# Filler matmuls added to the TensorE start-up sequence to hold its clock up

A Trainium2 kernel in raw Bass, reviewed for correctness before it was run.

## The reference

~~~python
import numpy as np
import jax
import jax.numpy as jnp
def _softmax(x, axis=-1):
    return jax.nn.softmax(x, axis=axis)
def _gelu(x):
    return jax.nn.gelu(x, approximate=True)
def _silu(x):
    return jax.nn.silu(x)
def _sigmoid(x):
    return jax.nn.sigmoid(x)
def _layernorm(x, axis=-1, eps=1e-05):
    m = jnp.mean(x, axis=axis, keepdims=True)
    v = jnp.var(x, axis=axis, keepdims=True)
    return (x - m) / jnp.sqrt(v + eps)
def _scatter_add(tgt, idx, src, axis=0):
    return tgt.at[idx].add(src)
def _segment_sum(src, seg, n):
    return jax.ops.segment_sum(src, seg, n)
kernel_name = 'mk_adaln_attn_ffn_d1_seqx_r4_76762b'
def setup_inputs(seed: int=0):
    np.random.seed(seed)
    _w = jnp.asarray
    def _rec_inputs():
        import jax
        import jax.numpy as jnp
        _rk = jax.random.key(seed)
        x = -7.109e-05 + 0.9999 * jax.random.normal(jax.random.fold_in(_rk, 1), (32, 64, 1024), jnp.float32)
        _lenS = 64 - jax.random.randint(jax.random.fold_in(_rk, 7), (32,), 0, max(1, 64 // 4) + 1, jnp.int32)
        _lenS2 = 64 - jax.random.randint(jax.random.fold_in(_rk, 8), (32,), 0, max(1, 64 // 4) + 1, jnp.int32)
        itok_B_0_15 = jax.random.randint(jax.random.fold_in(_rk, 11), (32,), 0, 16, jnp.int32)
        condB_coeff = 0.00219231 + 0.0100837 * jax.random.normal(jax.random.fold_in(_rk, 12), (32,), jnp.float32)
        _validS = jnp.arange(64)[None, :] < _lenS[:, None]
        _validS2 = jnp.arange(64)[None, :] < _lenS2[:, None]
        _causal = jnp.tril(jnp.ones((64, 64), dtype=bool))
        mask_Bx4096x4096_ik1 = jnp.where(jnp.ones((32, 1024, 1024), dtype=bool), 1, 0).astype(jnp.int32)
        return (x, itok_B_0_15, condB_coeff, mask_Bx4096x4096_ik1)
    x, itok_B_0_15, condB_coeff, mask_Bx4096x4096_ik1 = _rec_inputs()
    def _L0_cond_setup():
        import jax, jax.numpy as jnp
        import numpy as np
        NUM_CONDITIONS = 16
        IN_CH = 64
        OUT_CH = 64
        B = 64
        T = 1024
        key = jax.random.key(seed)
        k_x, k_w, k_c = jax.random.split(key, 3)
        x = jax.random.normal(k_x, (B, IN_CH, T), dtype=jnp.float32)
        bound = float(np.sqrt(6.0 / IN_CH))
        weights = jax.random.uniform(k_w, (NUM_CONDITIONS, IN_CH, OUT_CH), dtype=jnp.float32, minval=-bound, maxval=bound)
        condition = jax.random.randint(k_c, (B,), 0, NUM_CONDITIONS, dtype=jnp.int64)
        return {'x': x, 'weights': weights, 'condition': condition}
    _L0_cond_all = _L0_cond_setup()
    _L0_cond_in = {k: v for k, v in _L0_cond_all.items() if k in ('weights',)}
    del _L0_cond_all
    def _L0_attn_setup():
        import jax, jax.numpy as jnp
        import numpy as np
        import math
        FACTOR = 1
        key = jax.random.key(seed)
        x = jax.random.normal(key, (8, 128, 1024), dtype=jnp.float32)
        return {'x': x}
    _L0_attn_all = _L0_attn_setup()
    _L0_attn_in = {k: v for k, v in _L0_attn_all.items() if k in ()}
    del _L0_attn_all
    def _L0_cond2_setup():
        import jax, jax.numpy as jnp
        import numpy as np
        B, S, D_IN, D_OUT = (4, 128, 1024, 1024)
        key = jax.random.key(seed)
        k1, k2, k3, k4, k5 = jax.random.split(key, 5)
        hidden_states = jax.random.normal(k1, (B, S, D_IN), dtype=jnp.float32)
        W = jax.random.normal(k2, (D_OUT, D_IN), dtype=jnp.float32) * 0.02
        b = jax.random.normal(k3, (D_OUT,), dtype=jnp.float32) * 0.02
        coeff = jax.random.normal(k4, (B,), dtype=jnp.float32) * 0.01
        mask = jax.random.randint(k5, (B, D_IN, D_OUT), 0, 2, dtype=jnp.int32)
        return {'hidden_states': hidden_states, 'W': W, 'b': b, 'coeff': coeff, 'mask': mask}
    _L0_cond2_all = _L0_cond2_setup()
    _L0_cond2_in = {k: v for k, v in _L0_cond2_all.items() if k in ('W', 'b')}
    del _L0_cond2_all
    def _L0_ffn_setup():
        import jax, jax.numpy as jnp
        import numpy as np
        IN_F = 1024
        OUT_F = 1024
        B, S = (4, 512)
        def _quantize_weight(w_float):
            w_amax = jnp.abs(w_float).max()
            scale = jnp.where(w_amax == 0, 1.0, w_amax / 127.0)
            w_int8 = jnp.clip(jnp.round(w_float / scale), -127, 127).astype(jnp.int8)
            low4_amax = jnp.abs(w_int8.astype(jnp.float32)).max()
            low4_scale = jnp.where(low4_amax == 0, 1.0, low4_amax / 7.0)
            w_low = jnp.clip(jnp.round(w_int8.astype(jnp.float32) / low4_scale), -7, 7).astype(jnp.int8)
            w_rec = jnp.round(w_low.astype(jnp.float32) * low4_scale).astype(jnp.int8)
            w_high = jnp.clip(w_int8.astype(jnp.int32) - w_rec.astype(jnp.int32), -7, 7).astype(jnp.int8)
            reg_b = (w_rec.astype(jnp.int32) + w_high.astype(jnp.int32)).astype(jnp.int8)
            return (reg_b, scale.astype(jnp.float32))
        key = jax.random.key(seed)
        k1, k2, k3 = jax.random.split(key, 3)
        w_float = jax.random.normal(k1, (OUT_F, IN_F), dtype=jnp.float32) * 0.02
        reg_b, w_scale = _quantize_weight(w_float)
        x = jax.random.normal(k2, (B, S, IN_F), dtype=jnp.float32)
        bias = jax.random.normal(k3, (OUT_F,), dtype=jnp.float32) * 0.01
        return {'x': x, 'w_int': reg_b, 'w_scale': w_scale, 'bias': bias}
    _L0_ffn_all = _L0_ffn_setup()
    _L0_ffn_in = {k: v for k, v in _L0_ffn_all.items() if k in ('w_int', 'w_scale', 'bias')}
    del _L0_ffn_all
    return {'x': x, 'itok_B_0_15': itok_B_0_15, 'condB_coeff': condB_coeff, 'mask_Bx4096x4096_ik1': mask_Bx4096x4096_ik1, 'L0_cond_weights': _L0_cond_in['weights'], 'L0_cond2_W': _L0_cond2_in['W'], 'L0_cond2_b': _L0_cond2_in['b'], 'L0_ffn_w_int': _L0_ffn_in['w_int'], 'L0_ffn_w_scale': _L0_ffn_in['w_scale'], 'L0_ffn_bias': _L0_ffn_in['bias']}
def reference(x, itok_B_0_15, condB_coeff, mask_Bx4096x4096_ik1, L0_cond_weights, L0_cond2_W, L0_cond2_b, L0_ffn_w_int, L0_ffn_w_scale, L0_ffn_bias):
    import jax
    import jax.numpy as jnp
    def _L0_cond_ref(x, weights, condition):
        import jax, jax.numpy as jnp
        import numpy as np
        NUM_CONDITIONS = 16
        IN_CH = 64
        OUT_CH = 64
        B = 64
        T = 1024
        W = weights[condition]
        return jnp.einsum('bct,bcd->bdt', x, W)
    def _L0_attn_ref(x):
        import jax, jax.numpy as jnp
        import numpy as np
        import math
        FACTOR = 1
        B, C, L = x.shape
        xh = x[:, None]
        f = jnp.fft.rfft(xh, axis=-1)
        corr = jnp.fft.irfft(f * jnp.conj(f), n=L, axis=-1)
        top_k = int(FACTOR * math.log(L))
        weights, delay = jax.lax.top_k(corr, top_k)
        tmp_corr = jax.nn.softmax(weights, axis=-1)
        init_index = jnp.arange(L)
        idx = (init_index[None, None, None, None, :] + delay[..., None]) % L
        pattern = jnp.take_along_axis(xh[:, :, :, None, :], idx, axis=-1)
        delays_agg = jnp.sum(pattern * tmp_corr[..., None], axis=-2)
        return delays_agg[:, 0]
    def _L0_cond2_ref(hidden_states, W, b, coeff, mask):
        import jax, jax.numpy as jnp
        import numpy as np
        B, S, D_IN, D_OUT = (4, 128, 1024, 1024)
        output = jnp.einsum('bsi,oi->bso', hidden_states, W) + b
        sign = (2 * mask - 1).astype(hidden_states.dtype)
        diff = jnp.einsum('bsi,bio->bso', hidden_states, sign)
        return output + diff * coeff[:, None, None]
    def _L0_ffn_ref(x, w_int, w_scale, bias):
        import jax, jax.numpy as jnp
        import numpy as np
        IN_F = 1024
        OUT_F = 1024
        B, S = (4, 512)
        def _quantize_weight(w_float):
            w_amax = jnp.abs(w_float).max()
            scale = jnp.where(w_amax == 0, 1.0, w_amax / 127.0)
            w_int8 = jnp.clip(jnp.round(w_float / scale), -127, 127).astype(jnp.int8)
            low4_amax = jnp.abs(w_int8.astype(jnp.float32)).max()
            low4_scale = jnp.where(low4_amax == 0, 1.0, low4_amax / 7.0)
            w_low = jnp.clip(jnp.round(w_int8.astype(jnp.float32) / low4_scale), -7, 7).astype(jnp.int8)
            w_rec = jnp.round(w_low.astype(jnp.float32) * low4_scale).astype(jnp.int8)
            w_high = jnp.clip(w_int8.astype(jnp.int32) - w_rec.astype(jnp.int32), -7, 7).astype(jnp.int8)
            reg_b = (w_rec.astype(jnp.int32) + w_high.astype(jnp.int32)).astype(jnp.int8)
            return (reg_b, scale.astype(jnp.float32))
        x_amax = jnp.abs(x).max()
        x_scale = jnp.where(x_amax == 0, jnp.float32(1.0), x_amax / 127.0)
        x_int8 = jnp.clip(jnp.round(x / x_scale), -127, 127).astype(jnp.int8)
        out_i32 = jnp.einsum('bsk,nk->bsn', x_int8.astype(jnp.int32), w_int.astype(jnp.int32))
        combined_scale = (x_scale * w_scale).astype(jnp.bfloat16)
        out = out_i32.astype(jnp.bfloat16) * combined_scale
        out = out + bias
        return out
    x = x + _L0_attn_ref(_L0_cond_ref(x, L0_cond_weights, itok_B_0_15))
    x = x + _L0_ffn_ref(_L0_cond2_ref(x, L0_cond2_W, L0_cond2_b, condB_coeff, mask_Bx4096x4096_ik1), L0_ffn_w_int, L0_ffn_w_scale, L0_ffn_bias)
    return x
_drawn_inputs = setup_inputs
def setup_inputs(seed=0):
    import zlib
    import numpy as np
    out = dict(_drawn_inputs(seed))
    spreads = {}
    factors = {'L0_cond2_b': 3.304, 'L0_ffn_bias': 8.0}
    for name, (base, spread) in spreads.items():
        noise = np.random.default_rng([zlib.crc32(name.encode()), seed]).standard_normal(out[name].shape)
        drawn = base * np.exp(spread * noise) if base else spread * noise
        out[name] = jnp.asarray(drawn.astype(out[name].dtype))
    for name, factor in factors.items():
        out[name] = (out[name] * factor).astype(out[name].dtype)
    return out
~~~

## The kernel before

This version passed the check below.

Parts that the change does not touch are left out, as marked.

~~~python
from contextlib import ExitStack
import numpy as np
import concourse.bass as bass
from concourse import mybir
F32 = mybir.dt.float32
F32R = mybir.dt.float32r
BF16 = mybir.dt.bfloat16
I32 = mybir.dt.int32
I8 = mybir.dt.int8
U32 = mybir.dt.uint32
ALU = mybir.AluOpType
ACT = mybir.ActivationFunctionType
AX = mybir.AxisListType
P = 128
B, C, L = 32, 64, 1024
PAIRS = B * C // P
HALF = L // 2
KC = L // P
QT = L // 4
TAU = QT + 2
TOPK = 6
NCOND = 16
MAGIC = 12582912.0
NB = 4
RING = 3 * NB
KEPT = PAIRS - 2
DVE_CONV, ACT_CONV = 5, 3
def transform_tables():
# ... lines 29 to 44 left out
    return (fwd.astype(np.float32), inv.transpose(1, 0, 2).copy().astype(np.float32), alt.astype(np.float32),
            np.eye(P, dtype=np.float32))
def wait(eng, sem, value):
    if not isinstance(value, int) or value > 0:
        eng.wait_ge(sem, value)
def adaln_attn_ffn(nc, x_in, itok, coeff, mask, cond_w, w2t, b2, wqt, w_scale, bias, t_fwd, t_inv, t_alt, t_eye, out):
    x_rows = x_in.rearrange("(n a) c t -> n (a c) t", a=2)
    out_rows = out.rearrange("(n a) c t -> n (a c) t", a=2)
    mask_units = mask.rearrange("b (u k p) o -> b u p k o", k=2, p=P)
    x1_dram = nc.dram_tensor("x1_scratch", (PAIRS, P, L), F32, kind="Internal").ap()
    h2_dram = nc.dram_tensor("h2_scratch", (PAIRS, P, KC, P), F32, kind="Internal").ap()
    with ExitStack() as ctx:
        place = {}
        def sb(name, shape, dt):
            place[name] = -(-nc.sbuf_base // 32) * 32
            return ctx.enter_context(nc.sbuf_tensor(name, shape, dt))
        def over(earlier, name, shape, dt):
            return nc.alloc_sbuf_tensor_at(name, shape, dt, offset=place[earlier])
        def ps(name, shape):
            return ctx.enter_context(nc.psum_tensor(name, shape, F32))
        def sem(name):
            return ctx.enter_context(nc.semaphore(name))
# ... lines 67 to 78 left out
        y = [sb(f"y{q}", [P, L], F32) for q in range(2)]
        fold = sb("fold", [P, 2, HALF], F32)
        fold_sum = sb("fold_sum", [P, 2, QT], F32)
        yt_hi, yt_lo = sb("yt_hi", [P, KC, P], F32R), sb("yt_lo", [P, KC, P], F32R)
        pt_hi, pt_lo = yt_hi[:, 0:4, :], yt_lo[:, 0:4, :]
        sq = sb("sq", [P, L], F32)
        ce = sb("ce", [P, TAU], F32)
        corr = sb("corr", [P, L], F32)
        top = sb("top", [P, 8], F32)
        neg_top = sb("neg_top", [P, 1], F32)
        expo = sb("expo", [P, 8], F32)
        exp_sum = sb("exp_sum", [P, 1], F32)
        off_top = sb("off_top", [P, 1], F32)
        need = sb("need", [P, 1], F32)
        flag = sb("flag", [1, 1], I32)
        prob = sb("prob", [P, 8], F32)
        lag = sb("lag", [P, 8], U32)
        bit_u = sb("bit_u", [P, 10, 8], U32)
        bit = sb("bit", [P, 10, 8], F32)
        bit_not = sb("bit_not", [P, 10, 8], F32)
        amax_cols = sb("amax_cols", [P, PAIRS], F32)
        xs = [sb(f"xs{q}", [P, KC, 4, C], F32R) for q in range(2)]
        xw = sb("xw", [P, KC, P], F32R)
        sign = sb("sign", [P, 4, L], F32R)
        h2 = sb("h2", [P, L], F32)
        h2t = sb("h2t", [P, KC, P], F32)
        att = ps("att", [P, 2, HALF])
        turn = [ps(f"turn{h}", [P, 4, P]) for h in range(2)]
        dif = ps("dif", [P, 2, HALF])
        lin = ps("lin", [P, 2, HALF])
        w_words = over("yt_hi", "w_words", [P, KC, L // 4], I32)
        w_i8 = w_words[:].bitcast(I8)
        w_bf = over("fwd_hi", "w_bf", [P, KC, L], BF16)
        back = over("mask_i", "back", [P, RING, 2, L], F32)
        rnd = over("xs0", "rnd", [P, 2, L], F32)
        q8 = over("fold", "q8", [P, 2, KC, P], BF16)
        acc = over("corr", "acc", [P, 2, L], BF16)
        scaled = over("sq", "scaled", [P, 2, L], BF16)
        res = over("sign", "res", [P, NB, L], F32)
        bias_row = x[0]
        prod = [att, dif]
        wsc, amax, amax_all, zero, rest, quot, xsc, inv_scale, both32, magic = (
            sb(n, [P, 1], F32) for n in ["wsc", "amax", "amax_all", "zero", "rest", "quot", "xsc", "inv_scale",
                                         "both32", "magic"])
        both = sb("both", [P, 1], BF16)
        def slot(h, j, which):
            if isinstance(h, int):
                return back[:, (NB * h + j) % RING, which, :]
            return back[:, bass.ds(NB * h + j, 1), which, :].rearrange("p a t -> p (a t)")
        def h2_of(h, j):
            if isinstance(h, int) and NB * h + j >= KEPT:
                return (x[1][:], h2t[:].rearrange("p k r -> p (k r)"))[NB * h + j - KEPT]
            return slot(h, j, 0)
        def x1_of(h, j):
            if isinstance(h, int) and NB * h + j >= KEPT:
                return y[NB * h + j - KEPT][:]
            return slot(h, j, 1)
        const_in = sem("const_in")
        eye_in = sem("eye_in")
        table_in = [sem(f"table_in{i}") for i in range(4)]
        w_in = [sem("w_in0"), sem("w_in1")]
        x_in = [sem("x_in0"), sem("x_in1")]
        cond_in = sem("cond_in")
        mask_in = [sem(f"mask_in{u}") for u in range(4)]
        x1_stored = [sem("x1_stored0"), sem("x1_stored1")]
        h2_stored = sem("h2_stored")
        started = sem("started")
        y_mm, yt_mm, f_mm, pt_mm, corr_mm, flag_mm, xt_mm = map(
            sem, ["y_mm", "yt_mm", "f_mm", "pt_mm", "corr_mm", "flag_mm", "xt_mm"])
        sign_used, lin_mm, ht_mm = map(sem, ["sign_used", "lin_mm", "ht_mm"])
        y_sb, yt_hi_sb, sq_sb, pt_hi_sb, exp_sb, xt_hi_sb = map(
            sem, ["y_sb", "yt_hi_sb", "sq_sb", "pt_hi_sb", "exp_sb", "xt_hi_sb"])
        act_sign, dif_sb, ht_sb, table_hi_sb, w_hi_sb = map(
            sem, ["act_sign", "dif_sb", "ht_sb", "table_hi_sb", "w_hi_sb"])
        yt_lo_sb, power_sb, pt_lo_sb, ce_sb, corr_sb, top_sb = map(
            sem, ["yt_lo_sb", "power_sb", "pt_lo_sb", "ce_sb", "corr_sb", "top_sb"])
        small_sb, need_sb, flag_sb, x1_sb, xt_lo_sb = map(
            sem, ["small_sb", "need_sb", "flag_sb", "x1_sb", "xt_lo_sb"])
        dve_sign, s_sb, h2_sb, amax_sb, table_lo_sb, w_lo_sb, general, first_folds = map(
            sem, ["dve_sign", "s_sb", "h2_sb", "amax_sb", "table_lo_sb", "w_lo_sb", "general", "first_folds"])
        pool_const, fold1_sb, fold2_sb, mirror_sb, xw_sb = map(
            sem, ["pool_const", "fold1_sb", "fold2_sb", "mirror_sb", "xw_sb"])
        wq_in, scale_in = sem("wq_in"), sem("scale_in")
        h2_back = [sem(f"h2_back{i}") for i in range(NB)]
        x1_back = [sem(f"x1_back{i}") for i in range(NB)]
        stored = [sem(f"stored{i}") for i in range(NB)]
        wq_act, wq_dve, amax_all_sb, amax_row_sb, sc_sb, magic_set, scales = map(
            sem, ["wq_act", "wq_dve", "amax_all_sb", "amax_row_sb", "sc_sb", "magic_set", "scales"])
        low_sb, rnd_sb, q_sb, mm_done, acc_sb, scaled_sb, xb_sb, res_sb = map(
            sem, ["low_sb", "rnd_sb", "q_sb", "mm_done", "acc_sb", "scaled_sb", "xb_sb", "res_sb"])
        w_stage = [over("sign", "w_stage0", [P, 4, L], F32), over("xs0", "w_stage1", [P, 4, L], F32)]
        staged = [(fwd_hi[:, 0:4, :], fwd_lo[:, 0:4, :], h2[:], t_fwd[:, 0:4, :]),
                  (fwd_hi[:, 4:8, :], fwd_lo[:, 4:8, :], h2t[:].rearrange("p k r -> p (k r)"), t_fwd[:, 4:8, :]),
                  (inv_hi[:, 0:3, :], inv_lo[:, 0:3, :], corr[:, 0:3 * TAU], t_inv[:, 0:3, :]),
                  (inv_hi[:, 3:4, :], inv_lo[:, 3:4, :], ce[:], t_inv[:, 3:4, :])]
        block = ctx.enter_context(nc.Block())
        def snapped(eng, value):
            if not isinstance(value, int):
                eng.compute_val(value)
            return value
        def keep_apart(eng):
            eng.wait_ge(started, 1)
        def rows_of(b):
            return slice(C * b, C * b + C)
        def iterations(eng, body, last=1):
            body(0, 0)
            body(0, 1)
            with eng.Fori(1, PAIRS // 2 - last) as h:
                body(h, 0)
                body(h, 1)
            for h in range(PAIRS // 2 - last, PAIRS // 2):
                body(h, 0)
                body(h, 1)
        def turns(eng, body):
            for j in range(NB):
                body(0, j)
            with eng.Fori(1, PAIRS // NB - 1) as h:
                for j in range(NB):
                    body(h, j)
            for j in range(NB):
                body(PAIRS // NB - 1, j)
        def exists(pair):
            return not isinstance(pair, int) or 0 <= pair < PAIRS
        def kept(pair):
            return isinstance(pair, int) and pair >= KEPT
        DVE_OF = {0: [0], 1: [2], 2: [4], 3: [6, 7]}
        ACT_OF = {0: [1], 1: [3], 2: [5], 3: []}
        DVE_COUNT = {0: 1, 2: 2, 4: 3, 6: 4, 7: 5}
        ACT_COUNT = {1: 1, 3: 2, 5: 3}
        def wait_sign(eng, b, chunk):
            if chunk in DVE_COUNT:
                eng.wait_ge(dve_sign, b * DVE_CONV + DVE_COUNT[chunk])
            else:
                eng.wait_ge(act_sign, b * ACT_CONV + ACT_COUNT[chunk])
        def unit_of(p, s):
            return 2 * p + s // 4, s % 4
        @block.sync
        def _(sp):
            def load_x(pair, h, q):
                wait(sp, x1_sb, pair - 1)
                sp.dma_start(x[q][:], x_rows[pair]).then_inc(x_in[q], 16)
            def load_cond(pair):
                for b in range(2):
                    v = sp.value_load(tok[0:1, bass.ds(2 * pair + b, 1)], min_val=0, max_val=NCOND - 1)
                    if b == 0:
                        wait(sp, y_mm, pair)
                    sp.dma_start(cond[rows_of(b), rows_of(b)], cond_w[v]).then_inc(cond_in, 16)
            def load_mask(b, u):
                sp.dma_start(mask_i[:, 2 * u:2 * u + 2, :], mask_units[b, u]).then_inc(mask_in[u], 16)
            sp.dma_start(tok[:], itok.rearrange("(a n) -> a n", a=1)).then_inc(const_in, 16)
            sp.dma_start(x[0][:], x_rows[0]).then_inc(x_in[0], 16)
            sp.dma_start(eye[:], t_eye).then_inc(eye_in, 16)
            sp.wait_ge(const_in, 16)
            sp.wait_ge(pool_const, 2)
            load_cond(0)
            for i, (_, _, stage, table) in enumerate(staged):
                if i == 2:
                    sp.dma_start(x[1][:], x_rows[1]).then_inc(x_in[1], 16)
                sp.dma_start(stage, table.rearrange("p k o -> p (k o)")).then_inc(table_in[i], 16)
            load_cond(1)
            sp.dma_start(w_stage[0][:], w2t[:, 0:4, :]).then_inc(w_in[0], 16)
            sp.dma_start(alt[:], t_alt).then_inc(const_in, 16)
            sp.dma_start(coef[:], coeff.rearrange("(a n) -> a n", a=1).broadcast_to([P, B])).then_inc(const_in, 16)
            sp.dma_start(bias2[:], b2).then_inc(const_in, 16)
            sp.dma_start(w_stage[1][:], w2t[:, 4:8, :]).then_inc(w_in[1], 16)
            for u in range(4):
                load_mask(0, u)
            load_cond(2)
            load_x(2, 1, 0)
            sp.wait_ge(dve_sign, 1)
            sp.wait_ge(act_sign, 1)
            load_mask(1, 0)
# ... lines 251 to 318 left out
        def _(pe):
# ... lines 320 to 323 left out
            def cond_y(m, h, q, dst=att):
# ... lines 325 to 328 left out
                for n in range(2):
                    mm = pe.matmul(dst[:, n, :], cond[:], x[q][:, n * HALF:(n + 1) * HALF], start=True, stop=True)
                mm.then_inc(y_mm, 1)
            def transpose_y(m, waits):
# ... lines 333 to 338 left out
                        buf, i = srcs[2 * half + c // 2]
                        mm = pe.transpose(turn[half][:, c, :], buf[:, i, (c % 2) * P:(c % 2 + 1) * P], eye[:])
                    mm.then_inc(yt_mm, 1)
            def transform(m, dst=att, sets=range(4)):
                pe.wait_ge(yt_hi_sb, 2 * m + 2)
                pe.wait_ge(yt_lo_sb, 2 * m + 2)
                for i in sets:
                    bank, col = i % 2, i // 2
                    for c in range(2):
                        k = 2 * i + c
                        mm = three(dst[:, bank, col * QT:(col + 1) * QT], yt_hi[:, k, :], yt_lo[:, k, :],
                                   fwd_hi[:, k, :], fwd_lo[:, k, :], c == 0, c == 1)
                if 3 in sets:
                    mm.then_inc(f_mm, 1)
            def transpose_power(n, y_evac):
                pe.wait_ge(power_sb, n + 1)
                wait(pe, y_sb, y_evac)
                for c, at in enumerate([0, P, 2 * QT, 2 * QT + P]):
                    mm = pe.transpose(att[:, 0, c * P:(c + 1) * P], sq[:, at:at + P], eye[:])
                mm.then_inc(pt_mm, 1)
            def correlation(n):
                pe.wait_ge(pt_hi_sb, n + 1)
                pe.wait_ge(pt_lo_sb, n + 1)
                for i in range(2):
                    for c in range(2):
                        k = 2 * i + c
                        mm = three(att[:, i, 0:TAU], pt_hi[:, k, :], pt_lo[:, k, :],
                                   inv_hi[:, k, :], inv_lo[:, k, :], c == 0, c == 1)
                mm.then_inc(corr_mm, 1)
            def count_needed(n):
                pe.wait_ge(need_sb, n + 1)
                pe.matmul(att[0:1, 0, 0:1], need[:], ones[:], start=True, stop=True).then_inc(flag_mm, 1)
            def transpose_x1(n, q, after):
                pe.wait_ge(x1_sb, n + 1)
                for half in range(2):
                    wait(pe, yt_lo_sb, after + half + 1)
                    for c in range(4):
                        k = 4 * half + c
                        mm = pe.transpose(turn[half][:, c, :], y[q][:, k * P:(k + 1) * P], eye[:])
                    mm.then_inc(xt_mm, 1)
            def difference(p, q, s):
                b, u = unit_of(p, s)
                par = s // 4
                if u == 0:
                    wait(pe, s_sb, b)
                if s == 0:
                    pe.wait_ge(xt_hi_sb, 2 * p + 2)
                    pe.wait_ge(xt_lo_sb, 2 * p + 2)
                for c in (2 * u, 2 * u + 1):
                    wait_sign(pe, b, c)
                    lhs = xs[q][:, c, 2 * par:2 * par + 2, :].rearrange("p a r -> p (a r)")
                    for n in range(2):
                        mm = pe.matmul(dif[:, n, :], lhs, sign[:, c % 4, n * HALF:(n + 1) * HALF],
                                       start=(c == 0), stop=(c == KC - 1))
                    mm.then_inc(sign_used, 1)
            def linear(p, q, k):
                if k == 0:
                    wait(pe, h2_sb, p)
                    if isinstance(p, int) and p == 0:
                        pe.wait_ge(sq_sb, 2)
                        pe.wait_ge(w_hi_sb, KC)
                        pe.wait_ge(w_lo_sb, KC)
                if k % 4 == 0:
                    pe.wait_ge(xw_sb, 2 * p + k // 4 + 1)
                lo = xs[q][:, k, 1:3, :].rearrange("p a r -> p (a r)")
                for n in range(2):
                    cols = slice(n * HALF, (n + 1) * HALF)
                    mm = three(lin[:, n, :], xw[:, k, :], lo, w_hi[:, k, cols], w_lo[:, k, cols],
                               k == 0, k == KC - 1)
                if k == KC - 1:
                    mm.then_inc(lin_mm, 1)
            def transpose_h2(o):
                pe.wait_ge(h2_sb, o + 1)
                for half in range(2):
                    pe.wait_ge(xt_lo_sb, 2 * o + 2 + half + 1 if exists(o + 1) and not isinstance(o, int) else
                               min(2 * o + 2 + half + 1, 2 * PAIRS))
                    for c in range(4):
                        k = 4 * half + c
                        mm = pe.transpose(turn[half][:, c, :], h2[:, k * P:(k + 1) * P], eye[:])
                    mm.then_inc(ht_mm, 1)
            cond_y(0, 0, 0)
            pe.wait_ge(eye_in, 16)
            pe.wait_ge(first_folds, 6)
            transpose_y(0, lambda half: [])
            pe.wait_ge(table_hi_sb, 2)
            pe.wait_ge(table_lo_sb, 2)
            transform(0)
            cond_y(1, 0, 1, lin)
            transpose_power(0, 0)
            pe.wait_ge(table_hi_sb, 4)
            pe.wait_ge(table_lo_sb, 4)
            correlation(0)
            transpose_y(1, lambda half: [(yt_lo_sb, half + 1)])
            transform(1, lin, [0, 1])
            count_needed(0)
            transform(1, lin, [2, 3])
            transpose_x1(0, 0, 2)
            def linear_at(p, q, s):
                chunks = {1: [0], 2: [1], 3: [2], 4: [3], 5: [4], 6: [5], 7: [6, 7]}
                if isinstance(p, int) and p == PAIRS - 1:
                    chunks = {1: [0, 1], 2: [2, 3], 3: [4, 5], 4: [6, 7]}
                for k in chunks.get(s, []):
                    linear(p, q, k)
            def body(h, q):
                p = 2 * h + q
                m, n, o = p + 2, p + 1, p - 1
                if isinstance(p, int) and p == 0:
                    difference(p, q, 0)
                    difference(p, q, 1)
                    cond_y(m, h + 1, q)
                    transpose_power(n, m + 1)
                else:
                    if exists(m):
                        cond_y(m, h + 1, q)
                    difference(p, q, 0)
                    if exists(n):
                        transpose_power(n, m + 1 if exists(m) else 0)
                    difference(p, q, 1)
                linear_at(p, q, 1)
                if exists(o):
                    transpose_h2(o)
                if exists(n):
                    correlation(n)
                difference(p, q, 2)
                linear_at(p, q, 2)
                difference(p, q, 3)
                linear_at(p, q, 3)
                linear_at(p, q, 4)
                if exists(m):
                    if exists(o):
                        transpose_y(m, lambda half: [(ht_sb, p)])
                    else:
                        transpose_y(m, lambda half: [(xt_lo_sb, half + 1)])
                difference(p, q, 4)
                if exists(n):
                    count_needed(n)
                difference(p, q, 5)
                linear_at(p, q, 5)
                difference(p, q, 6)
                linear_at(p, q, 6)
                if exists(n):
                    if exists(m):
                        transpose_x1(n, 1 - q, 2 * m)
                    else:
                        pe.wait_ge(ht_sb, p)
                        transpose_x1(n, 1 - q, 0)
                if exists(m):
                    transform(m)
                difference(p, q, 7)
                linear_at(p, q, 7)
            iterations(pe, body)
            transpose_h2(PAIRS - 1)
            pe.wait_ge(wq_dve, 5)
            pe.wait_ge(wq_act, 3)
            def product(h, j):
                pair = NB * h + j
                pe.wait_ge(q_sb, pair + 1)
                wait(pe, acc_sb, pair - 1)
                for n in range(2):
                    for k in range(KC):
                        mm = pe.matmul(prod[j % 2][:, n, :], q8[:, j % 2, k, :], w_bf[:, k, n * HALF:(n + 1) * HALF],
                                       start=(k == 0), stop=(k == KC - 1))
                mm.then_inc(mm_done, 1)
            turns(pe, product)
        @block.scalar
        def _(act):
            def evac_y(m, h, q, src=att):
                act.wait_ge(y_mm, m + 1)
                wait(act, x1_stored[q], 16 * h)
                nc.scalar.activation(y[q][:].rearrange("p (n c) -> p n c", n=2), src[:], ACT.Copy).then_inc(y_sb, 1)
            def yt_high(m):
                for half in range(2):
                    act.wait_ge(yt_mm, 2 * m + half + 1)
                    nc.scalar.activation(yt_hi[:, 4 * half:4 * half + 4, :], turn[half][:], ACT.Copy)\
                        .then_inc(yt_hi_sb, 1)
            def squares(m, src=att):
                act.wait_ge(f_mm, m + 1)
                wait(act, x1_sb, m)
# ... lines 517 to 540 left out
            def scaled_other_part(b, par, before):
                act.wait_ge(sign_used, KC * b + KC)
                wait(act, ht_mm, before)
                nc.scalar.activation(h2[rows_of(par), :].rearrange("p (n c) -> p n c", n=2), dif[rows_of(1 - par)],
                                     ACT.Copy, scale=coef[rows_of(1 - par), bass.ds(b, 1)]).then_inc(dif_sb, 1)
            def evac_h2(o):
# ... lines 547 to 649 left out
        def _(dve):
# ... lines 651 to 665 left out
            def correlations(n):
# ... lines 667 to 670 left out
                nc.vector.tensor_tensor(corr[:, 0:QT + 1], ce[:, 0:QT + 1], att[:, 1, 0:QT + 1], ALU.add)
                nc.vector.tensor_tensor(corr[:, HALF:HALF + QT + 1], ce[:, 0:QT + 1], att[:, 1, 0:QT + 1],
                                        ALU.subtract).then_inc(corr_sb, 1)
            def top_values(n):
# ... lines 675 to 704 left out
                with dve.Fori(0, TOPK) as i:
                    src = y[q]
                    for j in range(10):
                        d, dst = 1 << j, (corr, sq)[j % 2]
                        dve.wait_ge(general, per * i + base + 3 * j)
                        nc.vector.tensor_scalar(dst[:], src[:], bit_not[:, j, bass.ds(i, 1)], None, ALU.mult)\
                            .then_inc(general, 1)
                        dve.wait_ge(general, per * i + base + 3 * j + 1)
                        for to, fr in ((slice(0, L - d), slice(d, L)), (slice(L - d, L), slice(0, d))):
                            nc.vector.scalar_tensor_tensor(out=dst[:, to], in0=src[:, fr],
                                                           scalar=bit[:, j, bass.ds(i, 1)], in1=dst[:, to],
                                                           op0=ALU.mult, op1=ALU.add).then_inc(general, 1)
                        src = dst
                    dve.wait_ge(general, per * i + base + 30)
                    nc.vector.scalar_tensor_tensor(out=x[q][:], in0=src[:], scalar=prob[:, bass.ds(i, 1)],
                                                   in1=x[q][:], op0=ALU.mult, op1=ALU.add).then_inc(general, 1)
                dve.wait_ge(general, per * TOPK + base)
                nc.vector.tensor_copy(y[q][:], x[q][:]).then_inc(general, 1)
                dve.wait_ge(general, per * TOPK + base + 1)
                dve.sem_clear(general)
            def make_x1(n, q):
                dve.wait_ge(flag_mm, n + 1)
                nc.vector.tensor_copy(flag[:], att[0:1, 0, 0:1]).then_inc(flag_sb, 1)
                made = snapped(dve, n + 1)
                keep_apart(dve)
                dve.wait_ge(flag_sb, made)
                rows = dve.value_load(flag[0:1, 0:1])
                with dve.If(rows > 0):
                    shifted_rows(q)
                with dve.Else():
                    nc.vector.tensor_tensor(y[q][:], x[q][:], y[q][:], ALU.add).then_inc(general, 1)
                    dve.wait_ge(general, 1)
                    dve.sem_clear(general)
                dve.nop().then_inc(x1_sb, 1)
            def xt_low(n, q):
                for half in range(2):
                    dve.wait_ge(xt_hi_sb, 2 * n + half + 1)
                    ks = slice(4 * half, 4 * half + 4)
                    nc.vector.tensor_tensor(xs[q][:, ks, 1:3, :],
                                            turn[half][:].rearrange("p k (a r) -> p k a r", a=2),
                                            xs[q][:, ks, 0:4:3, :].bitcast(F32), ALU.subtract).then_inc(xt_lo_sb, 1)
            def convert(p, s):
                b, u = unit_of(p, s)
                if isinstance(b, int) and b >= B:
                    return
                for c in DVE_OF[u]:
                    dve.wait_ge(mask_in[u], 16 * b + 16)
                    wait(dve, sign_used, KC * b + c - 3)
                    nc.vector.tensor_scalar(sign[:, c % 4, :], mask_i[:, c, :], 2.0, -1.0, ALU.mult, ALU.add)\
                        .then_inc(dve_sign, 1)
            def both_parts(b, par):
                dve.wait_ge(dif_sb, b + 1)
                r = rows_of(par)
                part = h2[r, :].rearrange("p (n c) -> p n c", n=2)
                nc.vector.scalar_tensor_tensor(out=part, in0=dif[r], scalar=coef[r, bass.ds(b, 1)], in1=part,
                                               op0=ALU.mult, op1=ALU.add).then_inc(s_sb, 1)
            def add_linear(o):
                dve.wait_ge(s_sb, 2 * o + 2)
                dve.wait_ge(lin_mm, o + 1)
                nc.vector.tensor_tensor(h2[:].rearrange("p (n c) -> p n c", n=2), lin[:],
                                        h2[:].rearrange("p (n c) -> p n c", n=2), ALU.add).then_inc(h2_sb, 1)
            def abs_max(o):
                dve.wait_ge(ht_sb, o + 1)
                src = x[1][:] if isinstance(o, int) and o == KEPT else h2t[:].rearrange("p k r -> p (k r)")
                nc.vector.tensor_reduce(amax_cols[:, bass.ds(o, 1)], src, AX.X,
                                        ALU.max, apply_absolute_value=True).then_inc(amax_sb, 1)
            def table_low(i):
                hi, lo, stage, _ = staged[i]
                dve.wait_ge(table_hi_sb, i + 1)
                nc.vector.tensor_tensor(lo.rearrange("p k o -> p (k o)"), stage,
                                        hi.rearrange("p k o -> p (k o)").bitcast(F32), ALU.subtract)\
                    .then_inc(table_lo_sb, 1)
            def integer_weights(p, k):
                if isinstance(p, int) and p == PAIRS - 1:
                    dve.wait_ge(wq_in, 16)
                    nc.vector.tensor_copy(w_bf[:, k, :], w_i8[:, k, :]).then_inc(wq_dve, 1)
            def weights_low(k):
                dve.wait_ge(w_hi_sb, k + 1)
                nc.vector.tensor_tensor(w_lo[:, k, :], w_stage[k // 4][:, k % 4, :], w_hi[:, k, :].bitcast(F32),
                                        ALU.subtract).then_inc(w_lo_sb, 1)
            dve.wait_ge(y_sb, 1)
            first, last = y[0][:, 0:HALF], y[0][:, L - 1:HALF - 1:-1]
            nc.vector.tensor_tensor(fold[:, 0, :], first, last, ALU.add).then_inc(first_folds, 1)
            nc.vector.tensor_tensor(fold[:, 1, :], first, last, ALU.subtract).then_inc(first_folds, 1)
            for i in range(2):
                dve.wait_ge(first_folds, 1 + i)
                first, last = fold[:, i, 0:QT], fold[:, i, HALF - 1:QT - 1:-1]
                nc.vector.tensor_tensor(fold_sum[:, i, :], first, last, ALU.add).then_inc(first_folds, 1)
            for i in range(2):
                dve.wait_ge(first_folds, 3 + i)
                first, last = fold[:, i, 0:QT], fold[:, i, HALF - 1:QT - 1:-1]
                nc.vector.tensor_tensor(first, first, last, ALU.subtract).then_inc(first_folds, 1)
            table_low(0)
            table_low(1)
            yt_low(0)
            table_low(2)
            table_low(3)
            power(0)
            power_low(0)
            weights_low(0)
            weights_low(1)
            dve.wait_ge(const_in, 4 * 16)
            correlations(0)
            weights_low(2)
            yt_low(1)
            weights_low(3)
            top_values(0)
            weights_low(4)
            needed(0)
            weights_low(5)
            make_x1(0, 0)
            convert(0, 0)
            weights_low(6)
            xt_low(0, 0)
            weights_low(7)
            def body(h, q):
                p = 2 * h + q
                m, n, o = p + 2, p + 1, p - 1
                if exists(n):
                    power(n)
                if exists(o):
                    both_parts(2 * p - 1, 1)
                convert(p, 1)
                if exists(o):
                    add_linear(o)
                convert(p, 2)
                if exists(n):
                    power_low(n)
                convert(p, 3)
                integer_weights(p, 0)
                if exists(n):
                    correlations(n)
                convert(p, 4)
                integer_weights(p, 1)
                convert(p, 5)
                integer_weights(p, 2)
                if exists(n):
                    top_values(n)
                both_parts(2 * p, 0)
                if exists(o):
                    abs_max(o)
                if exists(n):
                    needed(n)
                if exists(m):
                    yt_low(m)
                convert(p, 6)
                integer_weights(p, 3)
                if exists(n):
                    make_x1(n, 1 - q)
                convert(p, 7)
                integer_weights(p, 4)
                if exists(n):
                    xt_low(n, 1 - q)
                convert(p, 8)
            iterations(dve, body)
            both_parts(2 * PAIRS - 1, 1)
            add_linear(PAIRS - 1)
            abs_max(PAIRS - 1)
            dve.wait_ge(amax_sb, PAIRS)
            nc.vector.tensor_reduce(amax[:], amax_cols[:], AX.X, ALU.max).then_inc(amax_row_sb, 1)
            dve.wait_ge(amax_all_sb, 1)
# ... lines 866 to 911 left out
        def _(pool):
# ... lines 913 to 916 left out
            def folds(m, q):
                pool.wait_ge(y_sb, m + 1)
                wait(pool, yt_mm, 2 * m)
                first, last = y[q][:, 0:HALF], y[q][:, L - 1:HALF - 1:-1]
                nc.gpsimd.tensor_tensor(fold[:, 0, :], first, last, ALU.add).then_inc(fold1_sb, 1)
                nc.gpsimd.tensor_tensor(fold[:, 1, :], first, last, ALU.subtract).then_inc(fold1_sb, 1)
                for i in range(2):
                    pool.wait_ge(fold1_sb, 4 * m - 2 + i)
                    first, last = fold[:, i, 0:QT], fold[:, i, HALF - 1:QT - 1:-1]
                    nc.gpsimd.tensor_tensor(fold_sum[:, i, :], first, last, ALU.add).then_inc(fold1_sb, 1)
                pool.wait_ge(fold1_sb, 4 * m)
                for i in range(2):
                    first, last = fold[:, i, 0:QT], fold[:, i, HALF - 1:QT - 1:-1]
                    ins = nc.gpsimd.tensor_tensor(first, first, last, ALU.subtract)
                ins.then_inc(fold2_sb, 1)
            def mirror(n):
                made = snapped(pool, n + 1)
                keep_apart(pool)
                pool.wait_ge(corr_sb, made)
                nc.gpsimd.tensor_copy(corr[:, QT + 1:HALF], corr[:, L - QT - 1:HALF:-1])
                nc.gpsimd.tensor_copy(corr[:, L - QT + 1:L], corr[:, QT - 1:0:-1]).then_inc(mirror_sb, 1)
            def side_by_side(p, q):
# ... lines 939 to 942 left out
                for half in range(2):
                    ks = slice(4 * half, 4 * half + 4)
                    nc.gpsimd.tensor_copy(xw[:, ks, :].rearrange("p k (a r) -> p k a r", a=2),
                                          xs[q][:, ks, 0:4:3, :]).then_inc(xw_sb, 1)
            folds(1, 1)
# ... lines 948 to 965 left out
def kernel(x, itok_B_0_15, condB_coeff, mask_Bx4096x4096_ik1, L0_cond_weights, L0_cond2_W, L0_cond2_b,
# ... lines 967 to 986 left out
    args = [nc.dram_tensor(f"in_{k}", a.shape, mybir.dt.from_np(a.dtype), kind="ExternalInput").ap()
            for k, a in arrays.items()]
    out = nc.dram_tensor("out", (B, C, L), F32, kind="ExternalOutput").ap()
# ... lines 990 to 993 left out
~~~

## The change

The start-up part of the TensorE program waits repeatedly on loads, folds and evacuations, so the array falls back to its slow clock. This version sets a small bf16 tile of ones with one VectorE `memset` and issues groups of filler matmuls on it between the start-up steps. The results go into a PSUM bank that nothing uses yet. The tile borrows the space of `xw`, which the main loop fills later, so no SBUF is added.

~~~diff
--- before.py
+++ after.py
@@ -155,8 +155,9 @@
         small_sb, need_sb, flag_sb, x1_sb, xt_lo_sb = map(
             sem, ["small_sb", "need_sb", "flag_sb", "x1_sb", "xt_lo_sb"])
         dve_sign, s_sb, h2_sb, amax_sb, table_lo_sb, w_lo_sb, general, first_folds = map(
             sem, ["dve_sign", "s_sb", "h2_sb", "amax_sb", "table_lo_sb", "w_lo_sb", "general", "first_folds"])
+        warm_sb = sem("warm_sb")
         pool_const, fold1_sb, fold2_sb, mirror_sb, xw_sb = map(
             sem, ["pool_const", "fold1_sb", "fold2_sb", "mirror_sb", "xw_sb"])
         wq_in, scale_in = sem("wq_in"), sem("scale_in")
         h2_back = [sem(f"h2_back{i}") for i in range(NB)]
@@ -166,8 +167,9 @@
             sem, ["wq_act", "wq_dve", "amax_all_sb", "amax_row_sb", "sc_sb", "magic_set", "scales"])
         low_sb, rnd_sb, q_sb, mm_done, acc_sb, scaled_sb, xb_sb, res_sb = map(
             sem, ["low_sb", "rnd_sb", "q_sb", "mm_done", "acc_sb", "scaled_sb", "xb_sb", "res_sb"])
         w_stage = [over("sign", "w_stage0", [P, 4, L], F32), over("xs0", "w_stage1", [P, 4, L], F32)]
+        warm = over("xw", "warm", [P, HALF], BF16)
         staged = [(fwd_hi[:, 0:4, :], fwd_lo[:, 0:4, :], h2[:], t_fwd[:, 0:4, :]),
                   (fwd_hi[:, 4:8, :], fwd_lo[:, 4:8, :], h2t[:].rearrange("p k r -> p (k r)"), t_fwd[:, 4:8, :]),
                   (inv_hi[:, 0:3, :], inv_lo[:, 0:3, :], corr[:, 0:3 * TAU], t_inv[:, 0:3, :]),
                   (inv_hi[:, 3:4, :], inv_lo[:, 3:4, :], ce[:], t_inv[:, 3:4, :])]
@@ -415,25 +417,38 @@
                     for c in range(4):
                         k = 4 * half + c
                         mm = pe.transpose(turn[half][:, c, :], h2[:, k * P:(k + 1) * P], eye[:])
                     mm.then_inc(ht_mm, 1)
+            def keep_warm(count):
+                for _ in range(count):
+                    pe.matmul(dif[:, 0, :], warm[:, 0:P], warm[:], start=True, stop=True)
+            pe.wait_ge(warm_sb, 1)
+            keep_warm(14)
             cond_y(0, 0, 0)
+            keep_warm(10)
             pe.wait_ge(eye_in, 16)
             pe.wait_ge(first_folds, 6)
             transpose_y(0, lambda half: [])
+            keep_warm(4)
             pe.wait_ge(table_hi_sb, 2)
             pe.wait_ge(table_lo_sb, 2)
             transform(0)
             cond_y(1, 0, 1, lin)
             transpose_power(0, 0)
+            keep_warm(4)
             pe.wait_ge(table_hi_sb, 4)
             pe.wait_ge(table_lo_sb, 4)
             correlation(0)
+            keep_warm(8)
             transpose_y(1, lambda half: [(yt_lo_sb, half + 1)])
+            keep_warm(4)
             transform(1, lin, [0, 1])
+            keep_warm(3)
             count_needed(0)
             transform(1, lin, [2, 3])
+            keep_warm(3)
             transpose_x1(0, 0, 2)
+            keep_warm(5)
             def linear_at(p, q, s):
                 chunks = {1: [0], 2: [1], 3: [2], 4: [3], 5: [4], 6: [5], 7: [6, 7]}
                 if isinstance(p, int) and p == PAIRS - 1:
                     chunks = {1: [0, 1], 2: [2, 3], 3: [4, 5], 4: [6, 7]}
@@ -781,8 +796,9 @@
             def weights_low(k):
                 dve.wait_ge(w_hi_sb, k + 1)
                 nc.vector.tensor_tensor(w_lo[:, k, :], w_stage[k // 4][:, k % 4, :], w_hi[:, k, :].bitcast(F32),
                                         ALU.subtract).then_inc(w_lo_sb, 1)
+            nc.vector.memset(warm[:], 1.0).then_inc(warm_sb, 1)
             dve.wait_ge(y_sb, 1)
             first, last = y[0][:, 0:HALF], y[0][:, L - 1:HALF - 1:-1]
             nc.vector.tensor_tensor(fold[:, 0, :], first, last, ALU.add).then_inc(first_folds, 1)
             nc.vector.tensor_tensor(fold[:, 1, :], first, last, ALU.subtract).then_inc(first_folds, 1)
~~~

## The check

The check is the build for the chip, then a run in the instruction-level simulator with its race detector on. The run must end, and the outputs must be finite and agree with the reference within bounds. The ways it can end:

A. it passes
B. a data race: two accesses to the same memory (SBUF, PSUM or DRAM) that nothing orders, a PSUM bank conflict among them
C. a semaphore race: a wait that different increments can meet, or an increment or clear that is not ordered with a wait and can change what the wait sees
D. deadlock or hang: instructions wait on each other for ever, whether the build finds the cycle, the simulator stops, or the run times out
E. NaN or inf turns up in an output or on the way
F. wrong values: finite, but they differ from the reference by more than the check allows
G. a read of memory that was never written or still holds another tile's data, or an access out of bounds
H. the build refuses the kernel: no space, an operand or instruction that the hardware rules do not allow, or a check of the builder such as low-precision accumulation
I. the chip stops the program with an error

## The review, before the run

The change adds one semaphore, one VectorE memset, 55 filler matmuls (14+10+4+4+8+4+3+3+5) and one aliased tile, `warm = over("xw", "warm", [P, HALF], BF16)`.

**`warm` against `xw`: least trusted.** `xw` is `[P, KC, P]` F32R, 4096 bytes per partition. `warm` is 512 × 2 = 1024 bytes at the same offset, so it is `xw[:, 0:2, :]`. GpSimd writes `xw` in `side_by_side`. Its first copy has `ks = slice(0, 4)`, 2048 bytes, which covers all of `warm`.

What orders that first write after the last read of `warm`? Its source is `xs[q][:, ks, 0:4:3, :]`, the high part made by ScalarE. For pair 0 that follows from `xt_mm` reaching 2 in `transpose_x1(0, 0, 2)`, and then `xt_hi_sb` reaching 2. The release of the single `xw` buffer must be a wait on `lin_mm` for the previous pair. For p = 0 that value is 0, and the `wait` helper emits nothing for it.

The first 50 filler matmuls precede the transposes that raise `xt_mm`. PE order plus that semaphore therefore covers them.

The last group does not fit: `transpose_x1(0, 0, 2)` is followed by `keep_warm(5)`. These five matmuls read `warm[:, 0:P]` and `warm[:]` after the last `xt_mm` increment, and they carry no increment. The chain `xt_mm` → ScalarE → `xt_hi_sb` → GpSimd copy into `xw` passes them by.

The overlap is also real in time. Five 512-column matmuls take about 1.1 µs warm and 2.1 µs cold. By the Trainium skill (VectorE: DVE Perf Modes, its op cost table), a 512-element ScalarE read of PSUM costs about (172 + 512)/1.2 ≈ 570 ns. GpSimd can start writing while the fillers are still reading.

**Could omitted code close it?** The waits in `side_by_side` and the order of the GpSimd body are not shown. A later PE event would have to be awaited first. The only natural one is `folds(2, 0)`, which waits `y_sb` 3 and hence `cond_y(2)`, issued after the five fillers. That holds only if folds run before `side_by_side`. `linear(0, 0, 0)` waits `xw_sb` 1 early in the body, while `transpose_y(2)` needs the folds much later, so `side_by_side` first is by far the likelier order. `mirror(1)` cannot come first: it needs `correlation(1)`, which PE issues after `linear(0, 0, 0)`.

**PSUM `dif`.** Fillers write `dif[:, 0, :]` with `start=True, stop=True`. The start-up work uses `att`, `lin` and `turn`. The first `difference(0, 0, 0)` opens with `start=(c == 0)` on the same engine, so the filler values are discarded. ScalarE's read of `dif` waits for `sign_used`. No bank is shared with an open group. Safe.

**`warm_sb`.** One increment, from `nc.vector.memset(warm[:], 1.0)`, and one `pe.wait_ge(warm_sb, 1)`. The memset is VectorE's first shown instruction and waits for nothing, so no cycle forms. About 94 semaphores are visible, under the 256 on the core, of which some are reserved.

**Other aliases near `xw`.** `w_stage1` over `xs0` is 16384 bytes, exactly `xs0` plus `xs1`. `rnd` is 8192 bytes. Neither reaches `warm`.

**Uninitialised reads, shapes, dtypes.** `warm` is fully written before use. The operands are 128×128 and 128×512 bf16, and the output is one fp32 bank. Legal.

**Numerics.** Each filler gives 128. If the race does land, wrong bits reach only `dif`, which is restarted; `xw` itself is written only by GpSimd after the memset. The outputs would probably still agree, so the fault is one of ordering that the race detector reports.

**Deadlock.** Apart from the one on `warm_sb`, the filler matmuls add no wait, and the order of the existing waits is unchanged.

Chances: A 14%, B 78%, C 1%, D 2%, E 1%, F 1%, G 1%, H 2%, I 0%.

Forecast: B

## The result

The version failed with a data race.

~~~text
RaceCondition: Single-core race (core 0)
WRITE(xw) without proper synchronization with prior op READ(warm_59) which is PE instruction #148, but this WRITE is only synchronized with PE instructions through #143.
Prior Instruction I-1084 :  PE Matmult out=[dt.float32@dif_set:[[1024, 128], [1, 512]]] in=[dt.bfloat16@warm_59_set:[[512, 128], [1, 512]], dt.bfloat16@warm_59_set:[[512, 128], [1, 128]]] start_tensor_calc=True stop_tensor_calc=True tile_size=(128, 128) tile_position=(0, 0) 
Current Instruction I-5256 :  PL TensorCopy wait:S[xt_hi_sb]>=2 out=[dt.float32r@xw_set:[[1024, 128], [1, 512]]] in=[dt.float32r@xs0_set:[[2048, 128], [256, 4], [192, 2], [1, 64]]]  update:S[xw_sb]++1
~~~

## The repair

A later version passed the same check. Against the failing version:

~~~diff
--- before.py
+++ after.py
@@ -412,21 +412,21 @@
             def transpose_h2(o):
                 pe.wait_ge(h2_sb, o + 1)
                 for half in range(2):
                     pe.wait_ge(xt_lo_sb, 2 * o + 2 + half + 1 if exists(o + 1) and not isinstance(o, int) else
                                min(2 * o + 2 + half + 1, 2 * PAIRS))
                     for c in range(4):
                         k = 4 * half + c
                         mm = pe.transpose(turn[half][:, c, :], h2[:, k * P:(k + 1) * P], eye[:])
                     mm.then_inc(ht_mm, 1)
-            def keep_warm(count):
+            def keep_warm(count, idle=warm[:]):
                 for _ in range(count):
-                    pe.matmul(dif[:, 0, :], warm[:, 0:P], warm[:], start=True, stop=True)
+                    pe.matmul(dif[:, 0, :], idle[:, 0:P], idle, start=True, stop=True)
             pe.wait_ge(warm_sb, 1)
             keep_warm(14)
             cond_y(0, 0, 0)
             keep_warm(10)
             pe.wait_ge(eye_in, 16)
             pe.wait_ge(first_folds, 6)
             transpose_y(0, lambda half: [])
             keep_warm(4)
             pe.wait_ge(table_hi_sb, 2)
@@ -441,19 +441,20 @@
             keep_warm(8)
             transpose_y(1, lambda half: [(yt_lo_sb, half + 1)])
             keep_warm(4)
             transform(1, lin, [0, 1])
             keep_warm(3)
             count_needed(0)
             transform(1, lin, [2, 3])
             keep_warm(3)
             transpose_x1(0, 0, 2)
-            keep_warm(5)
+            pe.wait_ge(w_hi_sb, 1)
+            keep_warm(5, w_hi[:, 0, 0:HALF])
             def linear_at(p, q, s):
                 chunks = {1: [0], 2: [1], 3: [2], 4: [3], 5: [4], 6: [5], 7: [6, 7]}
                 if isinstance(p, int) and p == PAIRS - 1:
                     chunks = {1: [0, 1], 2: [2, 3], 3: [4, 5], 4: [6, 7]}
                 for k in chunks.get(s, []):
                     linear(p, q, k)
             def body(h, q):
                 p = 2 * h + q
                 m, n, o = p + 2, p + 1, p - 1
~~~

## Which parts matter

Each of these was run through the same check:

- only the part of the repair at lines 421 to 423 (from `def keep_warm(count):`) of the failing version: failed with a data race, as before

## Why

**The fault.** `warm = over("xw", "warm", [P, HALF], BF16)` puts the filler operand on the first 1024 bytes of each `xw` row (512 bf16 elements). GpSimd's first copy in `side_by_side` writes `xw[:, 0:4, :]`, 2048 bytes from the same start. Every read of `warm` must therefore end before that copy.

**The order that exists.** The tool prints the copy's wait as `S[xt_hi_sb]>=2`, which for pair 0 is both halves of the high part of `x1`. ScalarE makes those halves after TensorE's transposes in `transpose_x1(0, 0, 2)`, each half announced by `mm.then_inc(xt_mm, 1)`. The chain is: last transpose, `xt_mm`, ScalarE, `xt_hi_sb`, GpSimd copy. It proves that TensorE has finished everything up to the last transpose, and nothing after it.

**The reads outside that order.** The next lines on TensorE are:

`transpose_x1(0, 0, 2)`
`keep_warm(5)`

The five matmuls read `warm` and increment nothing. A wait on a later TensorE increment could show that they are done, but by the message the copy is not behind one.

**The numbers.** They fit if `three` is three matmuls (its body is left out) and waits are not counted. The start-up sequence then has:

- 14 fillers, 2 for `cond_y`, 10 fillers, 8 transposes, 4 fillers: 38.
- 24 for `transform(0)`, 2 for `cond_y`, 4 for `transpose_power`, 4 fillers, 12 for `correlation`: 84.
- 8 fillers, 8 transposes, 4 fillers, 12 for half of `transform(1, ...)`, 3 fillers, 1 for `count_needed`, 12 for the other half, 3 fillers: 135.
- 8 transposes in `transpose_x1`: 143. Then 5 fillers: 148.

The message says the write is synchronized through #143 and conflicts with the read in #148: the last transpose and the last filler. The other 50 fillers come before #143 and are ordered.

**The repair.** The line that removes the fault is `keep_warm(5, w_hi[:, 0, 0:HALF])`. The last group now reads `w_hi` and no longer touches bytes that `xw` shares, so no read of `warm` follows #143. This is a cure: the conflicting access is gone, not merely hidden from the checker.

The new parameter, `def keep_warm(count, idle=warm[:]):` with its matmul line, only makes that call possible. By default it issues the same matmuls as before, and the run with that part alone failed with the same class of race. The call at the end without the parameter would be a Python error (not run).

`pe.wait_ge(w_hi_sb, 1)` orders the new read after the write of `w_hi[:, 0, :]`. It cannot stall for long or deadlock. VectorE passes `weights_low(5)`, which waits for `w_hi_sb` 6, before `make_x1(0, 0)` raises `x1_sb`, and `transpose_x1(0, 0, 2)` has already waited for that increment. No run shows whether the repair would pass without this wait.

**Not settled.** Removing the last `keep_warm(5)`, or moving it before `transpose_x1(0, 0, 2)`, should also remove the race, since all reads of `warm` would then precede the last transpose; not run. The full body of `side_by_side` is left out, so its other waits are known only through the message.

## On a chip

On a chip the order is just as absent, but the outputs would very probably stay right: the fillers only read the shared bytes, and what they compute goes to `dif[:, 0, :]`, which `difference(0, 0, 0)` restarts with `start=(c == 0)` before anyone reads it. This rests on the code and on the Trainium skill's PSUM page, by which a first matmul of a group overwrites the old data; no chip run is shown.

## The review in hindsight

The review was right. The deciding step was to split the 55 fillers at the semaphore that releases the alias: "The first 50 filler matmuls precede the transposes that raise `xt_mm`", and the last five follow and "carry no increment". The message's #143 is the transpose just before that group, and #148 is the group's last filler.

It also looked for a later TensorE event that GpSimd might await first. It excluded `mirror(1)` by code order, since `linear(0, 0, 0)` waits for `xw_sb` and is issued before `correlation(1)`. It could only call `folds(2, 0)` unlikely, because the order of GpSimd's body is left out; the message settles that, since it has the write synchronized only through #143.

It kept the ordering fault apart from its effect: it said that the outputs would probably agree and chose the race all the same. That is what the detector reported.

## What to carry to other kernels

When a scratch tile borrows the space of a later buffer, find the first write of that buffer and the exact instruction whose increment releases it, then check that every use of the scratch tile is known to be complete when that increment fires: for TensorE matmuls, which complete in program order, by being issued before it, where that instruction is itself a matmul or transpose; for another engine's use, through a semaphore. Filler instructions that increment nothing, placed after that increment, are not covered by a wait on it. That their results are thrown away does not order their reads; end them before the releasing increment, or let the overwriting engine also wait on an increment of the last of them, or let them read a buffer that is already written, with that write ordered before them, and that nobody overwrites in that phase.
